# A change to a kernel

A Trainium2 kernel in raw Bass. Each change is traced through the code before it is run; then its result is given, and at the end why.

## The inputs

From the reference program:

~~~python
kernel_name = 'mk_perceiver_d2_seqx_r8_c82c2b'
~~~

The reference program's inputs, by name, type and shape:

~~~text
x: float32 [128, 32, 128]
ctx_768: float32 [128, 257, 96]
L0_xattn_Wq: float32 [128, 1024]
L0_xattn_Wk: float32 [96, 1024]
L0_xattn_Wv: float32 [96, 1024]
L0_xattn_Wo: float32 [1024, 128]
L0_xattn_bo: float32 [128]
L0_attn_Wq: float32 [128, 16, 64]
L0_attn_Wk: float32 [128, 16, 64]
L0_attn_Wv: float32 [128, 16, 64]
L0_attn_Wo: float32 [16, 64, 128]
L0_attn_proj: float32 [64, 64]
L0_attn_W1: float32 [128, 512]
L0_attn_b1: float32 [512]
L0_attn_W2: float32 [512, 128]
L0_attn_b2: float32 [128]
L0_attn_ln1_g: float32 [128]
L0_attn_ln1_b: float32 [128]
L0_attn_ln2_g: float32 [128]
L0_attn_ln2_b: float32 [128]
L0_ffn_gate_w: float32 [8, 128]
L0_ffn_w1: float32 [8, 128, 128]
L0_ffn_b1: float32 [8, 128]
L0_ffn_w2: float32 [8, 128, 128]
L0_ffn_b2: float32 [8, 128]
L0_ffn_w3: float32 [8, 128, 128]
L0_ffn_b3: float32 [8, 128]
L0_ffn_sw1: float32 [256, 128]
L0_ffn_sw2: float32 [256, 128]
L0_ffn_sw3: float32 [128, 256]
L1_xattn_q_w: float32 [128, 128]
L1_xattn_q_b: float32 [128]
L1_xattn_kv_w: float32 [96, 256]
L1_xattn_kv_b: float32 [256]
L1_xattn_proj_w: float32 [128, 128]
L1_xattn_proj_b: float32 [128]
L1_attn_Wq: float32 [128, 128]
L1_attn_Wk: float32 [128, 128]
L1_attn_Wv: float32 [128, 128]
L1_attn_Wo: float32 [128, 128]
L1_attn_bo: float32 [128]
L1_ffn_gate_w: float32 [32, 128]
L1_ffn_expert_gate: float32 [32, 64, 128]
L1_ffn_expert_up: float32 [32, 64, 128]
L1_ffn_expert_down: float32 [32, 128, 64]
L1_ffn_shared_gate_w: float32 [64, 128]
L1_ffn_shared_up_w: float32 [64, 128]
L1_ffn_shared_down_w: float32 [128, 64]
~~~

## The kernel

This version passes the check below. Parts that the changes do not touch are left out, as marked.

~~~python
from contextlib import ExitStack
import numpy as np
import concourse.bass as bass
from concourse import mybir
F32 = mybir.dt.float32
F32R = mybir.dt.float32r
ACT = mybir.ActivationFunctionType
ALU = mybir.AluOpType
AX = mybir.AxisListType
B, N, D = 128, 32, 128
P = 128
T = B * N // P
SEQ = P // N
C, CA = 96, 97
NK = 257
H = 16
# ... lines 17 to 24 left out
E0, E1 = 8, 32
# ... lines 26 to 31 left out
        sb = lambda n, s: ctx.enter_context(nc.sbuf_tensor(n, s, F32))
# ... lines 33 to 41 left out
        self.ps = ctx.enter_context(nc.psum_tensor("ps", [P, 8, 512], F32))
    def sem(self, name):
        self.sems.append(self.nc.alloc_semaphore(name))
        return self.sems[-1]
# ... lines 46 to 78 left out
def stage_xattn(nc, k, w, ctx_q, ctx_k, ctx_l, last_mask, scratch, next_loads, x_dram, ident):
    name = "l0"
    with ExitStack() as ctx:
        sb = lambda n, s: ctx.enter_context(nc.sbuf_tensor(f"{name}_{n}", s, F32))
        sem = lambda n: k.sem(f"{name}_{n}")
        ps = k.ps
# ... lines 85 to 114 left out
        S_B, W_B = 0, 4
        Q_B, Y_B, X_B = S_B, W_B, W_B + 1
# ... lines 117 to 126 left out
        counted, next_in, lp_ok, lp_set, lt_ok = sem("counted"), sem("next_in"), sem("lp_ok"), sem("lp_set"), sem("lt_ok")
# ... lines 128 to 140 left out
        def _(sp):
# ... lines 142 to 180 left out
            for t in range(2, early_tiles):
                load_next(t, t % 2)
                for dst, src in next_loads[few * (t - 2):few * (t - 1)]:
                    sp.dma_start(dst[:], src).then_inc(next_in, 16)
# ... lines 185 to 187 left out
            sp.wait_ge(next_in, 16 * len(next_loads))
        @block.tensor
        def _(pe):
            def turn_x(t):
                pe.wait_ge(xn_ok, t + 1)
                nc.tensor.transpose(ps[:, X_B, 0:P], xn[:, :], k.ident[:, :]).then_inc(xt_mm, 1)
# ... lines 194 to 332 left out
        def _(dve):
            def turned(t):
                dve.wait_ge(xt_mm, t + 1)
                nc.vector.tensor_copy(xnT[:, :], ps[:, X_B, 0:P]).then_inc(xt_sb, 1)
# ... lines 337 to 492 left out
        def _(pool):
            def normal(u, b, j, again):
# ... lines 495 to 497 left out
                nc.gpsimd.tensor_tensor(pn[:, b % 2, :, :], probs[:, b % 2, :, 0:NK - 1],
                                        rden[:, b, :, None].to_broadcast([P, HG, NK - 1]), ALU.mult).then_inc(norm_ok, 1)
                nc.gpsimd.tensor_tensor(last_p[:, j, HG * b:HG * b + HG], probs[:, b % 2, :, NK - 1], rden[:, b, :],
                                        ALU.mult).then_inc(lp_ok, 1)
            def spread_last(t, j):
                pool.wait_ge(lt_ok, t + 1)
                nc.gpsimd.tensor_tensor(last_bd[:, j, :, :], last_pT[:, None, :].to_broadcast([P, SEQ, N]),
                                        last_m[:, :, None].to_broadcast([P, SEQ, N]), ALU.mult).then_inc(last_ok, 1)
# ... lines 506 to 515 left out
def heads_weights(nc, ctx, w, ctx_t, ctx_l, last_mask):
    sizes = {"ka": [CA, D], "va": [CA, D], "wq": [P, D], "wo": [P, D], "hm4": [P, HG], "head_mask": [P, H], "qb": [P, 1]}
    sb = lambda n, size: ctx.enter_context(nc.sbuf_tensor(f"l1_{n}", size, F32))
    bufs = {n: sb(n, size) for n, size in sizes.items()}
# ... lines 520 to 525 stand in the diff
    with ExitStack() as ctx:
        sb = lambda n, s: ctx.enter_context(nc.sbuf_tensor(f"{name}_{n}", s, F32))
        sem = lambda n: k.sem(f"{name}_{n}")
        ps = k.ps
        scale = DH1 ** -0.5
        ka, va, wq, wo, hm4, hm, qb, ctxl, last_m, ctxT = [bufs[n] for n in (
            "ka", "va", "wq", "wo", "hm4", "head_mask", "qb", "ctxl", "last_m", "ctxT")]
# ... lines 533 to 537 left out
        K_W, V_AT = NK - 1, NK
        kv = sb("kv", [P, 2, SEQ, 2 * NK])
# ... lines 540 to 550 left out
        S_B, T_B, KV_B, O_B = 0, 4, 6, 7
# ... lines 552 to 558 left out
        cleared, lp_set, w_out, lw_in, next_in = sem("cleared"), sem("lp_set"), sem("w_out"), sem("lw_in"), sem("next_in")
# ... lines 560 to 570 left out
        def _(sp):
# ... lines 572 to 588 left out
            for dst, src in next_loads:
                sp.dma_start(dst[:], src).then_inc(next_in, 16)
# ... lines 591 to 594 left out
            sp.wait_ge(next_in, 16 * len(next_loads))
# ... lines 596 to 711 left out
        def _(dve):
# ... lines 713 to 765 left out
            nc.vector.tensor_tensor(wohm[:, :, :], wo[:, None, :].to_broadcast([P, H, D]),
                                    hm[:, :, None].to_broadcast([P, H, D]), ALU.mult).then_inc(masked, 1)
# ... lines 768 to 779 left out
        def _(act):
# ... lines 781 to 783 left out
            def turned(t):
                act.wait_ge(xt_mm, t + 1)
                nc.scalar.copy(xnT[:, :], ps[:, T_B, X_AT:X_AT + P]).then_inc(xt_sb, 1)
# ... lines 787 to 796 left out
            def store_kv(v, b, j):
                act.wait_ge(kv_mm, v + 1)
                both = kv[:, j, b, 0:2 * NK].rearrange("p (a c) -> p a c", c=NK)[:, :, 0:K_W]
                nc.scalar.copy(both, ps[:, KV_B, :].rearrange("p (a c) -> p a c", a=2)).then_inc(kv_sb, 1)
            def store_o(v, b, j):
                act.wait_ge(o_mm, v + 1)
                nc.scalar.copy(oT[:, j, :, b, :], ps[:, O_B, 0:P].rearrange("p (h n) -> p h n", h=HG)).then_inc(o_sb, 1)
# ... lines 804 to 820 left out
            nc.scalar.copy(vlast[:, :], ps[:, T_B + 1, 0:B]).then_inc(v_ok, 1)
            act.wait_ge(made, 2)
            nc.scalar.copy(klast[:, :], ps[:, O_B, 0:B]).then_inc(v_ok, 1)
# ... lines 824 to 838 left out
        def _(pool):
            def last_keys(t, j):
                nc.gpsimd.tensor_copy(kv[:, j, :, K_W:NK], klast[:, bass.ds(SEQ * t, SEQ)][:, :, None]).then_inc(kl_ok, 1)
            def spread(t, j):
                pool.wait_ge(q_sb, t + 1)
                shape = [P, SEQ, HG, N]
                nc.gpsimd.tensor_tensor(qbd[:, j, :, :, :],
                                        qT[:, :].rearrange("p (b n) -> p b n", b=SEQ)[:, :, None, :].to_broadcast(shape),
                                        hm4[:, None, :, None].to_broadcast(shape), ALU.mult).then_inc(qbd_ok, 1)
# ... lines 848 to 854 left out
            def spread_last(t):
                pool.wait_ge(lt_ok, t + 1)
                nc.gpsimd.tensor_tensor(last_bd[:, :, :], last_pT[:, None, :].to_broadcast([P, SEQ, N]),
                                        last_m[:, :, None].to_broadcast([P, SEQ, N]), ALU.mult).then_inc(last_ok, 1)
# ... lines 859 to 874 left out
def performer_weights(nc, ctx, w):
# ... lines 876 to 879 left out
    bufs = {n: ctx.enter_context(nc.sbuf_tensor(f"enc_{n}", size, F32)) for n, size in sizes.items()}
    return bufs, [(bufs[n], w[n]) for n in sizes]
def stage_performer(nc, k, bufs, kept):
    dn = float(DH0) ** -0.25
    with ExitStack() as ctx:
        sb = lambda n, s: ctx.enter_context(nc.sbuf_tensor(f"enc_{n}", s, F32))
        ps = k.ps
# ... lines 887 to 890 left out
        with ExitStack() as att:
            sb = lambda n, s: att.enter_context(nc.sbuf_tensor(f"enc_{n}", s, F32))
            sbr = lambda n, s: att.enter_context(nc.sbuf_tensor(f"enc_{n}", s, F32R))
# ... lines 894 to 896 left out
            xs = sbr("xs", [P, T, 2, P])
            shift = sb("shift", [P, T])
            W_Q, W_DQ, W_K, W_DK, W_V = range(5)
            NG = T // 4
# ... lines 901 to 917 left out
            ones, allmax = sb("ones", [1, P]), sb("allmax", [1, 1])
# ... lines 919 to 921 left out
            NH = len(held)
            stored, back = [sem(f"stored{n}") for n in range(NH)], [sem(f"back{n}") for n in range(2)]
# ... lines 924 to 928 left out
            X_B, PAIRS = 6, (0, 4, 2)
# ... lines 930 to 935 left out
            heads = lambda ap: ap.rearrange("p (h d) -> p h d", h=H)
# ... lines 937 to 1088 left out
            def _(act):
# ... lines 1090 to 1139 left out
                def turned(g):
# ... lines 1141 to 1143 left out
                    nc.scalar.copy(xf[:, g % 2, :], ps[:, X_B + g % 2, :]).then_inc(xf_ok, 1)
# ... lines 1145 to 1167 left out
            def _(dve):
                def diagonal(out, sq, ready, done, t):
                    dve.wait_ge(ready, t + 1)
                    nc.vector.tensor_reduce(out[:, :], heads(sq[:, :]), AX.X, ALU.add).then_inc(done, 1)
                def largest_q(t):
                    dve.wait_ge(dq_mm, t + 1)
                    nc.vector.tensor_reduce(mx[:, :], heads(both(BC)), AX.X, ALU.max).then_inc(mx_ok, 1)
# ... lines 1175 to 1177 left out
                def exponent_q(t, j):
                    dve.wait_ge(cc_ok, t + 1)
                    nc.vector.tensor_tensor(heads(eq[:, j, :]), heads(both(BC)),
                                            cc[:, :, None].to_broadcast([P, H, DH0]), ALU.subtract).then_inc(sub_ok, 1)
                def exponent_k(t, j, turns):
                    dve.wait_ge(back[j], 16 * turns)
                    dve.wait_ge(dk_ok, t + 1)
                    nc.vector.tensor_tensor(heads(ek[:, :]), heads(dash[:, j, :]),
                                            dk[:, :, None].to_broadcast([P, H, DH0]), ALU.subtract).then_inc(subk_ok, 1)
                def softened(t):
# ... lines 1188 to 1192 left out
                    nc.vector.tensor_tensor(by_par(pr[:, :, :]), s_all,
                                            by_par(rden[:, :, None]).to_broadcast([P, 2, 8, N]), ALU.mult).then_inc(p_ok, 1)
# ... lines 1195 to 1233 left out
                nc.vector.memset(ones[:, :], 1.0).then_inc(one_ok, 1)
# ... lines 1235 to 1255 left out
            def _(pool):
# ... lines 1257 to 1268 left out
                def halve_weights(n, w, src):
                    nc.gpsimd.tensor_copy(wide[:, 2 * w, :], src[:, :]).then_inc(halves, 1)
# ... lines 1271 to 1278 left out
        with ExitStack() as net:
            sb = lambda n, s: net.enter_context(nc.sbuf_tensor(f"net_{n}", s, F32))
            sem = lambda n: k.sem(f"net_{n}")
            PART = 4
            NG = T // PART
            w1g, cols = sb("w1g", [P, FF]), bufs["cols"]
            up_bias, down_bias, b1p = sb("up_bias", [P, NF]), sb("down_bias", [P, NF]), sb("b1p", [P, NF])
            ones = sb("ones", [P, P])
# ... lines 1287 to 1290 left out
            f4, neg_half, part = sb("f4", [P, 2, PART, D]), sb("neg_half", [P, PART]), sb("part", [P, 5, PART])
# ... lines 1292 to 1296 left out
            T_B, U_B, Y_B = 0, 2, 6
# ... lines 1298 to 1303 left out
            def _(pe):
# ... lines 1305 to 1309 left out
                def up(g, j, c, reused):
                    if reused:
                        pe.wait_ge(h_ok, NF * g + c - NF + 1)
                    nc.tensor.matmul(ps[:, U_B + c, :], w1g[:, c * P:c * P + P], nT[:, j, :], start=True,
                                     stop=True).then_inc(up_mm, 1)
# ... lines 1315 to 1354 left out
            def _(dve):
                nc.vector.memset(ones[:, :], 1.0).then_inc(set_ok, 1)
# ... lines 1357 to 1380 left out
                def variances(g):
# ... lines 1382 to 1388 left out
                    nc.vector.tensor_tensor(part[:, 2, :], col(2), col(5), ALU.add).then_inc(p_ok, 1)
# ... lines 1390 to 1433 left out
            def _(act):
# ... lines 1435 to 1444 left out
                def turned(g, j):
                    act.wait_ge(tr_mm, g + 1)
                    nc.scalar.copy(nT[:, j, :], ps[:, T_B + j, :]).then_inc(tr_ok, 1)
# ... lines 1448 to 1477 left out
            def _(pool):
                wide = [P, PART, D]
                def base(g, j):
                    pool.wait_ge(n_ok, PART * g + PART)
                    r, xs = part_of(res, g), part_of(k.x, g)
# ... lines 1483 to 1486 left out
                    nc.gpsimd.tensor_tensor(r, r, row[:, None, :].to_broadcast(wide), ALU.add).then_inc(base_ok, 1)
                    nc.gpsimd.tensor_tensor(xs, xs, rows[:, 4:5, :].to_broadcast(wide), ALU.add).then_inc(xb_ok, 1)
# ... lines 1489 to 1501 left out
                def added(g, j):
                    pool.wait_ge(fa_ok, g + 1)
                    n, xs = f4[:, j, :, :], part_of(k.x, g)
                    nc.gpsimd.tensor_tensor(n, n, rows[:, 3:4, :].to_broadcast(wide), ALU.mult).then_inc(g_ok, 1)
                    pool.wait_ge(g_ok, g + 1)
                    pool.wait_ge(xb_ok, g + 1)
                    nc.gpsimd.tensor_tensor(xs, n, xs, ALU.add).then_inc(x_ok, 1)
# ... lines 1509 to 1515 left out
def ranked_mask(nc, dve, count, s, gt, eq, lower, mask, n, keep, base):
# ... lines 1517 to 1521 left out
    nc.vector.tensor_tensor(eq, eq, lower[:, None, :, :].to_broadcast(shape), ALU.mult).then_inc(count, 1)
# ... lines 1523 to 1529 left out
def router_logits(nc, k, ctx, name, gate, gate_in, n_experts, logits, sb, sem):
    xn, xnT = sb("xn_r", [P, 2, D]), sb("xnT_r", [P, 2, P])
    xn_ok, xt_mm, xt_sb, lg_mm = sem("xn_ok_r"), sem("xt_mm_r"), sem("xt_sb_r"), sem("lg_mm")
    ps = k.ps
# ... lines 1534 to 1549 left out
    def scalar(act):
        with act.Fori(0, T // 2) as i:
            for j in range(2):
                act.wait_ge(xt_mm, 2 * i + j + 3)
# ... lines 1554 to 1560 stand in the diff
    with ExitStack() as ctx:
        sb = lambda n, s: ctx.enter_context(nc.sbuf_tensor(f"m0_{n}", s, F32))
        sbr = lambda n, s: ctx.enter_context(nc.sbuf_tensor(f"m0_{n}", s, F32R))
        sem = lambda n: k.sem(f"m0_{n}")
        ps = k.ps
        gate, lower = sb("gate", [P, E0]), sb("lower", [P, E0, E0])
        w1, w2, w3 = sb("w1", [P, ED]), sb("w2", [P, ED]), sb("w3", [P, ED])
        bcols = sb("bcols", [P, 3, E0])
        sw12, sw3 = sb("sw12", [P, 4 * P]), sb("sw3", [P, 2, D])
        wide = sbr("wide", [P, 4, ED])
        xn4, xf = sb("xn4", [P, 2, 4, D]), sb("xf", [P, T, P])
# ... lines 1572 to 1594 stand in the diff
        four = lambda b: ps[:, b, :].rearrange("p (t q) -> p t q", t=4)
        shared_no = lambda v: 2 * (v // UNITS) + SHARED.index(v % UNITS)
        is_shared = lambda v: v % UNITS in SHARED
        expert_no = lambda v: E0 * (v // UNITS) + v % UNITS - sum(s < v % UNITS for s in SHARED)
        unit_of = lambda n: [v for v in range(UNITS) if not is_shared(v)][n % E0] + UNITS * (n // E0)
        block = ctx.enter_context(nc.Block())
        @block.sync
        def _(sp):
            sp.dma_start(gate[:, :], w["gate"]).then_inc(g_in, 16)
            sp.dma_start(lower[:, :, :], w["lower"]).then_inc(g_in, 16)
            for dst, src in loads:
# ... lines 1606 to 1624 stand in the diff
            def route(g):
                pe.wait_ge(xf_ok, g + 1)
                for n in range(4):
                    t = 4 * g + n
                    last = nc.tensor.matmul(ps[:, L_B if g else FIRST_B, t * E0:t * E0 + E0], xf[:, t, :], gate[:, :],
                                            start=True, stop=True)
                last.then_inc(lg_mm, 1)
            def turn_gains(g, bank):
# ... lines 1633 to 1638 stand in the diff
                for n in range(4):
                    last = nc.tensor.transpose(ps[0:2 * E0, bank, n * P:n * P + P], comb[:, g % 2, n, :], k.ident[:, :])
                last.then_inc(ct_mm, 1)
            def up(v):
                g, b = v // UNITS, v % 2
                if v > 1:
                    pe.wait_ge(act_ok, v - 1)
                    if is_shared(v - 2):
                        pe.wait_ge(sh_ok, shared_no(v - 2) + 1)
                    else:
                        pe.wait_ge(g3_ok, expert_no(v - 2) + 1)
                if is_shared(v):
                    c = SHARED.index(v % UNITS)
                    pe.wait_ge(xl_ok, g + 1)
                    pe.nop(nofuse=True)
                    for half, done in ((0, g_mm), (1, u_mm)):
                        at_c = (2 * half + c) * P
                        product(nc, ps[:, 2 * half + b, :], [sw_wide[:, m, at_c:at_c + P] for m in range(2)],
                                [xg[:, g % 2, m, :] for m in range(2)]).then_inc(done, 1)
                else:
                    n = expert_no(v)
                    e = n % E0
                    pe.wait_ge(lo_ok, n + 1)
                    pe.nop(nofuse=True)
                    for half, done in ((0, g_mm), (1, u_mm)):
                        product(nc, ps[:, 2 * half + b, :], [wide[:, 2 * half + m, e * P:e * P + P] for m in range(2)],
                                [xs[:, n % 3, m, :] for m in range(2)]).then_inc(done, 1)
            def down(v):
                g = v // UNITS
                if is_shared(v):
                    c = SHARED.index(v % UNITS)
                    pe.wait_ge(sh_ok, shared_no(v) + 1)
                    if c == 0:
                        pe.wait_ge(ct_ok, min(g + 2, NG))
# ... lines 1673 to 1675 left out
                    for n in range(4):
                        last = nc.tensor.matmul(ps[:, ACC + g % 2, n * P:n * P + D], hh[:, v % 3, n * P:n * P + P],
                                                sw3[:, c, :], start=c + n == 0, stop=False)
                    last.then_inc(dn_mm, 1)
                else:
                    n = expert_no(v)
                    e = n % E0
# ... lines 1683 to 1685 left out
                    nc.tensor.matmul(ps[:, X2 + n % 2, :], w2[:, e * D:e * D + D], hh[:, v % 3, :],
                                     start=True, stop=True).then_inc(dn_mm, 1)
            def subtract_consts(g):
# ... lines 1689 to 1695 stand in the diff
                for n in range(4):
                    last = nc.tensor.matmul(ps[:, ACC + g % 2, n * P:n * P + D], acc[:, g % 2, n * P:n * P + P], k.ident[:, :],
                                            start=False, stop=n == 3)
                last.then_inc(at_mm, 1)
            def consts():
                pe.wait_ge(ba_ok, 1)
                for e in range(E0):
                    last = nc.tensor.matmul(ps[:, ACC + 1, e * E0:e * E0 + E0], w2[:, e * D:e * D + D], b1_act[:, :],
                                            start=True, stop=True)
                last.then_inc(c_mm, 1)
            def turn_consts():
                pe.wait_ge(c_ok, 2)
                nc.tensor.transpose(ps[0:E0, ACC + 1, 0:P], const[:, :], k.ident[:, :]).then_inc(constT_mm, 1)
            pe.wait_ge(g_in, 32)
            for g in range(NG):
# ... lines 1711 to 1713 left out
                pe.wait_ge(xa_ok, g + 1)
                for n in range(4):
                    last = nc.tensor.transpose(ps[:, X_B + g % 2, n * P:n * P + P], xn4[:, g % 2, n, :], k.ident[:, :])
# ... lines 1717 to 1723 stand in the diff
            pe.wait_ge(w_in, LOADED)
# ... lines 1725 to 1733 stand in the diff
                    subtract_consts(g - 1)
# ... lines 1735 to 1746 stand in the diff
            turn_back(NG - 1)
        @block.scalar
        def _(act):
# ... lines 1750 to 1757 left out
            def turned(g):
                act.wait_ge(xt_mm, g + 1)
                nc.scalar.copy(xf[:, 4 * g:4 * g + 4, :], four(X_B + g % 2)).then_inc(xf_ok, 1)
            def weights_high():
                act.wait_ge(w_in, LOADED)
                for n, src in enumerate((w1, w3)):
                    nc.scalar.copy(wide[:, 2 * n, :], src[:, :]).then_inc(wh_ok, 1)
                nc.scalar.copy(sw_wide[:, 0, :], sw12[:, :]).then_inc(wh_ok, 1)
            def input_high(g):
                if g > 1:
                    act.wait_ge(u_mm, UNITS * (g - 1))
# ... lines 1769 to 1783 stand in the diff
                    act.wait_ge(dn_mm, v - 2)
                from_up = ps[:, H1 + v % 2, :]
                if is_shared(v):
                    nc.scalar.activation(hh[:, v % 3, :], from_up, ACT.Silu).then_inc(act_ok, 1)
                else:
                    n = expert_no(v)
                    e = n % E0
                    nc.scalar.activation(hh[:, v % 3, :], from_up, ACT.Silu, bias=bcols[:, 0, e:e + 1]).then_inc(act_ok, 1)
                    act.wait_ge(u_mm, v + 1)
                    if n > 3:
                        act.wait_ge(y_ok, n - 3)
                    nc.scalar.activation(g3[:, n % 4, :], ps[:, X3 + v % 2, :], ACT.Identity,
                                         bias=bcols[:, 2, e:e + 1]).then_inc(g3_ok, 1)
# ... lines 1797 to 1799 left out
            for g in range(NG):
                if g < NG - 1:
                    normal(g + 1)
                turned(g)
# ... lines 1804 to 1831 stand in the diff
                if g > 1:
                    dve.wait_ge(xt_mm, g - 1)
                for n in (0, 1):
                    last = normalise(nc, k, xn4[:, g % 2, n, :], 4 * g + n)
                last.then_inc(xv_ok, 1)
            shape = [P, 4, E0, E0]
            def centred(t0, t1, bank, s):
                broad = [P, t1 - t0, E0]
                logits = ps[:, bank, t0 * E0:t1 * E0].rearrange("p (t e) -> p t e", e=E0)
                dve.wait_ge(lg_mm, t1 // 4)
                nc.vector.tensor_reduce(mx[:, t0:t1], logits, AX.X, ALU.max).then_inc(s, 1)
                dve.wait_ge(s, 1)
                nc.vector.tensor_tensor(lg[:, t0:t1, :], logits, mx[:, t0:t1, None].to_broadcast(broad),
                                        ALU.subtract).then_inc(s, 1)
            def scored(t0, t1, s, done):
# ... lines 1847 to 1851 left out
                nc.vector.tensor_tensor(lg[:, t0:t1, :], lg[:, t0:t1, :],
                                        mx[:, t0:t1, None].to_broadcast([P, t1 - t0, E0]), ALU.mult).then_inc(s, 1)
            def rank(g, part):
                base = RANK_OPS * g
                scores = lg[:, 4 * g:4 * g + 4, :]
                if part == 0:
                    if g == 0:
                        dve.wait_ge(st0, 5)
                        dve.wait_ge(g_in, 32)
                    elif g == 1:
                        dve.wait_ge(st, 5)
                    mine, other = scores[:, :, :, None], scores[:, :, None, :]
                    nc.vector.tensor_tensor(gt[:, :, :, :], other.to_broadcast(shape), mine.to_broadcast(shape),
                                            ALU.is_gt).then_inc(rk, 1)
                    nc.vector.tensor_tensor(eq[:, :, :, :], other.to_broadcast(shape), mine.to_broadcast(shape),
                                            ALU.is_equal).then_inc(rk, 1)
                elif part == 1:
                    dve.wait_ge(rk, base + 2)
                    nc.vector.tensor_tensor(eq[:, :, :, :], eq[:, :, :, :], lower[:, None, :, :].to_broadcast(shape),
                                            ALU.mult).then_inc(rk, 1)
                elif part == 2:
                    dve.wait_ge(rk, base + 3)
                    nc.vector.tensor_tensor(gt[:, :, :, :], gt[:, :, :, :], eq[:, :, :, :], ALU.add).then_inc(rk, 1)
                elif part == 3:
                    dve.wait_ge(rk, base + 4)
                    nc.vector.tensor_reduce(mask[:, :, :], gt[:, :, :, :], AX.X, ALU.add).then_inc(rk, 1)
                else:
                    dve.wait_ge(rk, base + 5)
                    if g > 1:
                        dve.wait_ge(ct_mm, g - 1)
                    nc.vector.tensor_scalar(comb[:, g % 2, :, 0:E0], mask[:, :, :], 2.0, 1.0, ALU.is_lt,
                                            ALU.subtract).then_inc(cb_ok, 1)
                    nc.vector.scalar_tensor_tensor(comb[:, g % 2, :, E0:2 * E0], mask[:, :, :], 2.0, scores, ALU.is_lt,
# ... lines 1885 to 1891 stand in the diff
                nc.vector.tensor_tensor(xg[:, g % 2, 1, :], turned_in(g), xg[:, g % 2, 0, :].bitcast(F32),
                                        ALU.subtract).then_inc(xl_ok, 1)
            def shared(v):
# ... lines 1895 to 1898 left out
            def weighed(v):
                n = expert_no(v)
                g, e = n // E0, n % E0
                dve.wait_ge(dn_mm, v + 1)
# ... lines 1903 to 1935 left out
            for g in range(NG - 1):
                normal(g + 1)
                if g == 1:
                    centred(0, 4, FIRST_B, st0)
                if g == 2:
                    scored(0, 4, st0, ex0_ok)
                    rank(0, 0)
                    rank(0, 1)
# ... lines 1944 to 1952 stand in the diff
                if v + 2 < NV and not is_shared(v + 2):
                    low(expert_no(v + 2))
                if is_shared(v):
                    shared(v)
                if v > 1 and not is_shared(v - 2):
# ... lines 1958 to 1963 left out
                    out(g - 1)
                if i == 5 and g:
                    count(g - 1)
# ... lines 1967 to 1979 stand in the diff
        @block.gpsimd
        def _(pool):
# ... lines 1982 to 1991 stand in the diff
                    m = n - g - 1
                    pool.wait_ge(y_ok, n + 1)
                    if m:
                        pool.wait_ge(acc_ok, m)
                    nc.gpsimd.tensor_tensor(acc[:, g % 2, :], acc[:, g % 2, :], yb[:, m % 3, :], ALU.add).then_inc(acc_ok, 1)
            def weights_low(n, src):
# ... lines 1998 to 2015 stand in the diff
    sizes = [(n, [P, D]) for n in ("wq", "wk", "wv", "wo", "bo")] + [("alibi", [P, H, N]), ("hm4", [P, HG])]
    bufs = [ctx.enter_context(nc.sbuf_tensor(f"al_{n}", size, F32)) for n, size in sizes]
    return bufs, [(b, w[n]) for b, (n, size) in zip(bufs, sizes)]
def moe1_weights(nc, ctx, w):
    cols = (E1 + 1) * I1
    sizes = {"wg": [P, cols], "wu": [P, cols], "wd": [P, E1 // 2 + 1, D], "gate": [P, E1], "lower": [P, 8, 8]}
    bufs = {n: ctx.enter_context(nc.sbuf_tensor(f"m1_{n}", size, F32)) for n, size in sizes.items()}
    loads = [(bufs[n], w[n]) for n in sizes]
    bufs["wide"] = ctx.enter_context(nc.sbuf_tensor("m1_wide", [P, 4, cols], F32R))
    return bufs, loads
def stage_alibi(nc, k, bufs, moe, next_loads):
    with ExitStack() as ctx:
        sb = lambda n, s: ctx.enter_context(nc.sbuf_tensor(f"al_{n}", s, F32))
        sem = lambda n: k.sem(f"al_{n}")
        ps = k.ps
# ... lines 2031 to 2033 left out
        next_in, wh_ok = sem("next_in"), sem("wh_ok")
        DA = DH1 + 1
# ... lines 2036 to 2049 left out
        S_B, KQ_B, V_B, O_B, X_B = 0, 4, 5, 6, 7
# ... lines 2051 to 2068 left out
        def part(n):
            return n // 2, slice(HALF * (n % 2), HALF * (n % 2) + HALF)
        @block.sync
        def _(sp):
            for dst, src in next_loads:
                sp.dma_start(dst[:], src).then_inc(next_in, 16)
            sp.wait_ge(next_in, 16 * len(next_loads))
        @block.tensor
        def _(pe):
# ... lines 2078 to 2110 left out
            def step(t, j, has):
# ... lines 2112 to 2118 left out
                if has(3):
                    pe.wait_ge(xn_ok, t + 4)
                    nc.tensor.transpose(ps[:, X_B, 0:P], xn[:, :], k.ident[:, :]).then_inc(xt_mm, 1)
# ... lines 2122 to 2129 left out
                if has(-1):
# ... lines 2131 to 2133 left out
                    nc.tensor.matmul(ps[:, X_B, W_AT:W_AT + D], aT[:, :], wo[:, :], start=True, stop=True).then_inc(wo_mm, 1)
# ... lines 2135 to 2140 left out
        def _(act):
# ... lines 2142 to 2144 left out
            def step(t, j, has):
                if has(3):
                    act.wait_ge(xt_mm, t + 4)
                if has(-1):
                    act.wait_ge(at_mm, t)
                    nc.scalar.copy(aT[:, :], ps[:, X_B, A_AT:A_AT + P]).then_inc(at_ok, 1)
                if has(3):
                    nc.scalar.copy(xnT[:, 1 - j, :], ps[:, X_B, 0:P]).then_inc(xt_sb, 1)
# ... lines 2153 to 2156 left out
                if has(2):
                    act.wait_ge(kq_mm, t + 3)
                    nc.scalar.copy(kq[:, :, :], ps[:, KQ_B, 0:2 * P].rearrange("p (a q) -> p a q", a=2)).then_inc(kq_ok, 1)
# ... lines 2160 to 2164 left out
                if not has(4) and has(0):
                    m, cols = part(t + 4 - T)
                    if t == T - 4:
                        act.wait_ge(next_in, 16 * len(next_loads))
                    nc.scalar.copy(wide[:, 2 * m, cols], raw[m][:, cols]).then_inc(wh_ok, 1)
# ... lines 2170 to 2175 left out
        def _(dve):
# ... lines 2177 to 2189 left out
            def residual(t):
# ... lines 2191 to 2193 left out
                nc.vector.tensor_tensor(xt, ps[:, X_B, W_AT:W_AT + D], xt, ALU.add).then_inc(x_ok, 1)
# ... lines 2195 to 2202 left out
            def divide(t):
                dve.wait_ge(o_mm, t + 1)
                src = ps[:, O_B, 0:H * DA].rearrange("p (h d) -> p h d", h=H)
                nc.vector.reciprocal(rec[:, :, None], src[:, :, DH1:DA]).then_inc(rec_ok, 1)
# ... lines 2207 to 2240 left out
def stage_moe1(nc, k, bufs, out_dram, comb_d):
    NX, NG, NCH, RANK_OPS = E1 + 1, T // 4, E1 // 2 + 1, 14
    NV, TURN_AT, LAG = NG * NCH, 10, 2
    BLOCKS = [(0, 2), (2, 6), (6, 12), (12, NCH)]
    with ExitStack() as ctx:
        sb = lambda n, s: ctx.enter_context(nc.sbuf_tensor(f"m1_{n}", s, F32))
        sbr = lambda n, s: ctx.enter_context(nc.sbuf_tensor(f"m1_{n}", s, F32R))
        sem = lambda n: k.sem(f"m1_{n}")
        ps = k.ps
        wd, wide, gate, lower = [bufs[n] for n in ("wd", "wide", "gate", "lower")]
        xs = sbr("xs", [P, T, 2, P])
# ... lines 2252 to 2258 left out
        comb, ct, cb = sb("comb", [P, T, NX]), sb("ct", [NX, 512]), sb("cb", [P, NCH, 512])
# ... lines 2260 to 2262 left out
        (g_mm, u_mm, sg_ok, hh_ok, h_ok, dn_mm, cb_ok, ct_mm, ct_ok, ct_out, x_ok, stored) = [sem(n) for n in (
            "g_mm u_mm sg_ok hh_ok h_ok dn_mm cb_ok ct_mm ct_ok ct_out x_ok stored").split()]
        back = [sem(f"back{n}") for n in range(len(BLOCKS))]
        GU_B, CT_B, ACC = 0, 4, 6
        X_B, L_B, FIRST_B = 0, 2, 5
        turned_in = lambda g: xf[:, 4 * g:4 * g + 4, :]
# ... lines 2269 to 2275 left out
        def _(sp):
            by_tile = out_dram.rearrange("(t p) d -> p t d", p=P)
            pairs = comb_d[0:E1, :].rearrange("(c two) n -> two c n", two=2)
            def keep(g):
                sp.wait_ge(ct_ok, g + 1)
                sp.dma_start(comb_d[:, 512 * g:512 * g + 512], ct[:, :]).then_inc(ct_out, 16)
                sp.wait_ge(ct_out, 16 * g + 16)
            def spread(g, n):
                a, b = BLOCKS[n]
                whole = min(b, NCH - 1)
                if g:
                    sp.wait_ge(h_ok, NCH * (g - 1) + b)
                for two in range(2):
                    src = pairs[two, a:whole, 512 * g:512 * g + 512]
                    sp.dma_start(cb[I1 * two:I1 * two + I1, a:whole, :],
                                 src[None, :, :].to_broadcast([I1, whole - a, 512])).then_inc(back[n], 16)
                if b > whole:
                    src = comb_d[E1:NX, 512 * g:512 * g + 512]
                    sp.dma_start(cb[0:I1, whole, :], src.to_broadcast([I1, 512])).then_inc(back[n], 16)
# ... lines 2295 to 2306 left out
        def _(pe):
# ... lines 2308 to 2314 left out
            def turn_combined(g):
                pe.wait_ge(cb_ok, g + 1)
                if g:
                    pe.wait_ge(ct_ok, g)
# ... lines 2319 to 2322 left out
            def up(v, g, c):
                rows, b = rows_of(c), GU_B + 2 * (v % 2)
                if c == 0:
                    pe.wait_ge(xl_ok, g + 1)
                if v > 1:
                    pe.wait_ge(hh_ok, v - 1)
                pe.nop(nofuse=True)
                for half, done in ((0, g_mm), (1, u_mm)):
                    product(nc, ps[0:rows, b + half, :], [wide[:, 2 * half + m, c * P:c * P + rows] for m in range(2)],
                            [group(m, g) for m in range(2)]).then_inc(done, 1)
            def down(v, g, c):
# ... lines 2334 to 2341 left out
                last.then_inc(dn_mm, 1)
# ... lines 2343 to 2369 left out
        def _(act):
# ... lines 2371 to 2378 left out
            def turned(g):
                act.wait_ge(xt_mm, g + 1)
                nc.scalar.copy(turned_in(g), four(X_B + g % 2)).then_inc(xf_ok, 1)
# ... lines 2382 to 2385 left out
            def combined_out(g):
                act.wait_ge(ct_mm, g + 1)
                if g:
                    act.wait_ge(ct_out, 16 * g)
                nc.scalar.copy(ct[:, :], ps[0:NX, CT_B, :]).then_inc(ct_ok, 1)
# ... lines 2391 to 2414 left out
        def _(dve):
# ... lines 2416 to 2425 left out
            def rank(g, part):
# ... lines 2427 to 2449 left out
                elif part == 5:
                    dve.wait_ge(rk, base + 7)
                    nc.vector.tensor_tensor(by_eight(ms[:, :, :]), by_eight(of(sc)),
                                            gm[:, :, :, None].to_broadcast([P, 4, 8, 4]), ALU.mult).then_inc(rk, 1)
# ... lines 2454 to 2480 left out
            def up(v, g, c):
                rows = rows_of(c)
                dve.wait_ge(sg_ok, v + 1)
                dve.wait_ge(u_mm, v + 1)
                if v > 2:
                    dve.wait_ge(dn_mm, v - 2)
                nc.vector.tensor_tensor(hh[0:rows, v % 3, :], ps[0:rows, GU_B + 2 * (v % 2) + 1, :], sg[0:rows, v % 2, :],
                                        ALU.mult).then_inc(hh_ok, 1)
            def out(g):
                dve.wait_ge(dn_mm, NCH * g + NCH)
# ... lines 2491 to 2493 left out
            nc.vector.memset(comb[:, :, E1:NX], 1.0).then_inc(ones_ok, 1)
# ... lines 2495 to 2519 left out
        def _(pool):
            def high(g):
                pool.wait_ge(xf_ok, g + 1)
                nc.gpsimd.tensor_copy(group(0, g), turned_in(g)).then_inc(xh_ok, 1)
            def weigh(v, g, c):
                rows, n = rows_of(c), block_of(c)
                pool.wait_ge(hh_ok, v + 1)
                pool.wait_ge(back[n], 16 * (3 if n == len(BLOCKS) - 1 else 2) * (g + 1))
                if v and (c == 0 or c == NCH - 1):
                    pool.wait_ge(h_ok, v)
                h = hh[0:rows, v % 3, :]
                nc.gpsimd.tensor_tensor(h, h, cb[0:rows, c, :], ALU.mult).then_inc(h_ok, 1)
            for g in range(NG):
                high(g)
            for v, g, c in units:
                weigh(v, g, c)
def program(nc, d, out, scratch, kept, combined):
    with ExitStack() as ctx:
        k = Core(nc, ctx)
        with ExitStack() as layer0:
            enc, enc_loads = performer_weights(nc, layer0, {n[2:]: a for n, a in d.items() if n.startswith("e_")})
            stage_xattn(nc, k, {n[3:]: a for n, a in d.items() if n.startswith("a0_")},
                        d["ctx_q"], d["ctx_k"], d["ctx_l"], d["last_mask1"], scratch, enc_loads, d["x"], d["ident"])
            stage_performer(nc, k, enc, kept)
        k.clear_sems()
# ... lines 2545 to 2552 stand in the diff
            stage_alibi(nc, k, al, moe, moe_loads)
            stage_moe1(nc, k, moe, out, combined)
def layout(v):
# ... lines 2556 to 2559 left out
    ca = np.concatenate([c, np.ones((B, NK, 1), f)], axis=2).reshape(T, SEQ, NK, CA)
    ctx_t = ca.transpose(0, 3, 1, 2).reshape(T, CA, SEQ * NK)[:, :C]
    ctx_q = np.tile(ctx_t.reshape(T, NQ, N, SEQ * NK).transpose(0, 2, 1, 3), (1, HG, 1, 1)).reshape(T, P, NQ * SEQ * NK)
    ctx_k = ca[:, :, :256, :C].reshape(T, SEQ, 8, N, C).transpose(0, 3, 1, 2, 4).reshape(T, N, SEQ * 8 * C)
    ctx_k = np.tile(ctx_k, (1, HG, 1))
    ctx_l = ca[:, :, 256].reshape(B, CA).T
# ... lines 2566 to 2570 left out
    d["a0_wkT"] = two(pad(np.asarray(v["L0_xattn_Wk"]).T))
    d["a0_wvT"] = two(pad(np.asarray(v["L0_xattn_Wv"]).T))
    d["a0_wo"] = two(np.asarray(v["L0_xattn_Wo"]))
# ... lines 2574 to 2579 stand in the diff
    d["a1_hm4"] = np.tile(np.repeat(np.eye(HG, dtype=f), DH1, axis=0), (HG, 1))
    d["a1_qb"] = np.asarray(v["L1_xattn_q_b"])[:, None]
    d["a1_bo"] = np.tile(np.asarray(v["L1_xattn_proj_b"])[None, None], (1, T, 1))
    d["last_mask1"] = last_mask.copy()
# ... lines 2584 to 2596 left out
    up = lambda n: np.asarray(v[n]).transpose(2, 0, 1).reshape(D, -1)
# ... lines 2598 to 2620 left out
def kernel(**inputs):
# ... lines 2622 to 2630 left out
    combined = nc.dram_tensor("combined", (E1 + 1, B * N), F32, kind="Internal").ap()
# ... lines 2632 to 2634 left out
~~~

## The check

Each version is built for the chip and then run in the instruction-level simulator with its race detector on. The run must end, and the outputs must be finite and agree with the reference within bounds. A version can fail by a data race, a semaphore race, a deadlock, NaN or inf, wrong values, a read of memory that it has not written, or a refusal by the build. The simulator fills memory that was never written with NaN and refuses most reads of bytes that still belong to an earlier tile.

## Change 1, to the kernel above

~~~diff
--- before.py
+++ after.py
@@ -520,6 +520,7 @@
     bufs["ctxl"], bufs["last_m"], bufs["ctxT"] = sb("ctxl", [CA, B]), sb("last_m", [P, SEQ]), sb("ctxT", [CA, 3, SEQ * NK])
     loads = [(bufs[n], w[n]) for n in sizes] + [(bufs["ctxl"], ctx_l), (bufs["last_m"], last_mask)]
     loads += [(bufs["ctxT"][0:C, j, :], ctx_t[t]) for t, j in ((0, 2), (1, 1))]
+    loads += [(bufs["ctxT"][C:CA, :, :], w["ones"])]
     return bufs, loads
 def stage_heads(nc, k, w, bufs, ctx_t, scratch, next_loads):
     name = "l1"
@@ -1554,7 +1555,7 @@
                 act.wait_ge(lg_mm, 2 * i + j + 1)
                 nc.scalar.copy(xnT[:, j, :], ps[:, j, 0:P]).then_inc(xt_sb, 1)
     return tensor, vector, scalar, lg_mm
-def stage_moe0(nc, k, w, next_loads, next_ones, gains_d):
+def stage_moe0(nc, k, w, next_loads, gains_d):
     ED, NG, UNITS = E0 * D, T // 4, 10
     NV, RANK_OPS = NG * UNITS, 5
     SHARED = (4, 9)
@@ -1572,23 +1573,23 @@
         shift, mx = sb("shift", [P, T]), sb("mx", [P, T])
         lg = sb("lg", [P, T, E0])
         gt, eq, mask = sb("gt", [P, 4, E0, E0]), sb("eq", [P, 4, E0, E0]), sb("mask", [P, 4, E0])
-        comb, ct, cb = sb("comb", [P, 2, 4, 2 * E0]), sb("ct", [2 * E0, 2, 512]), sb("cb", [P, 2, E0, 512])
+        comb, ct, cb = sb("comb", [P, 2, 4, 2 * E0]), sb("ct", [2 * E0, 3, 512]), sb("cb", [P, 2, E0, 512])
         b1_act, const, const_T = sb("b1_act", [P, E0]), sb("const", [P, E0]), sb("const_T", [E0, D])
         sw_wide, xg = sbr("sw_wide", [P, 2, 4 * P]), sbr("xg", [P, 2, 2, 512])
         xh_ok, xl_ok = sem("xh_ok"), sem("xl_ok")
-        xw, xs = sb("xw", [P, 3, 512]), sbr("xs", [P, 3, 2, 512])
+        xw, xs = sb("xw", [P, 4, 512]), sbr("xs", [P, 3, 2, 512])
         hh, g3 = sb("hh", [P, 3, 512]), sb("g3", [P, 4, 512])
         yb, acc = sb("yb", [P, 3, 512]), sb("acc", [P, 2, 512])
         (g_in, w_in, ln, sh_set, xv_ok, xa_ok, xt_mm, xf_ok, lg_mm, st0, ex0_ok, st, ex_ok, rk) = [
             sem(n) for n in "g_in w_in ln sh_set xv_ok xa_ok xt_mm xf_ok lg_mm st0 ex0_ok st ex_ok rk".split()]
         wh_ok, wl_ok, ba_ok, c_mm, c_ok, ct_ready = [sem(n) for n in "wh_ok wl_ok ba_ok c_mm c_ok ct_ready".split()]
-        constT_mm, next_in, row_ok = sem("constT_mm"), sem("next_in"), sem("row_ok")
+        constT_mm, next_in = sem("constT_mm"), sem("next_in")
         cb_ok, ct_mm, ct_ok, ct_out = sem("cb_ok"), sem("ct_mm"), sem("ct_ok"), sem("ct_out")
-        back = [sem("back0"), sem("back1")]
+        back = [sem(f"back{n}") for n in range(4)]
         (xw_ok, hi_ok, lo_ok, g_mm, u_mm, act_ok, g3_ok, sh_ok, dn_mm, y_ok, acc_ok, at_mm, x_ok) = [sem(n) for n in (
             "xw_ok hi_ok lo_ok g_mm u_mm act_ok g3_ok sh_ok dn_mm y_ok acc_ok at_mm x_ok").split()]
         H1, X3, X2, ACC = 0, 2, 4, 6
-        X_B, L_B, FIRST_B = 0, 2, 3
+        X_B, L_B, FIRST_B = 0, X2 + 1, X2
         loads = [(w1, w["w1"]), (w3, w["w3"]), (bcols, w["bcols"]), (sw12, w["sw12"]), (w2, w["w2"]), (sw3, w["sw3"])]
         LOADED = 16 * len(loads)
         turned_in = lambda g: xf[:, 4 * g:4 * g + 4, :].rearrange("p t q -> p (t q)")
@@ -1606,19 +1607,19 @@
                 sp.dma_start(dst[:], src).then_inc(w_in, 16)
             def spread(g):
                 sp.wait_ge(ct_ok, g + 1)
-                sp.dma_start(gains_d[0:E0, 512 * g:512 * g + 512], ct[E0:2 * E0, g % 2, :]).then_inc(ct_out, 16)
+                sp.dma_start(gains_d[0:E0, 512 * g:512 * g + 512], ct[E0:2 * E0, g % 3, :]).then_inc(ct_out, 16)
                 sp.wait_ge(ct_out, 16 * g + 16)
                 if g > 1:
                     sp.wait_ge(xw_ok, E0 * (g - 1))
-                for n in range(2):
-                    src = gains_d[4 * n:4 * n + 4, 512 * g:512 * g + 512]
-                    sp.dma_start(cb[:, g % 2, 4 * n:4 * n + 4, :],
-                                 src[None, :, :].to_broadcast([P, 4, 512])).then_inc(back[n], 16)
-            spread(0)
-            for dst, src in next_loads:
-                sp.dma_start(dst[:], src).then_inc(next_in, 16)
-            for g in range(1, NG):
+                for n in range(4):
+                    src = gains_d[2 * n:2 * n + 2, 512 * g:512 * g + 512]
+                    sp.dma_start(cb[:, g % 2, 2 * n:2 * n + 2, :],
+                                 src[None, :, :].to_broadcast([P, 2, 512])).then_inc(back[n], 16)
+            for g in range(NG):
                 spread(g)
+                if g == 1:
+                    for dst, src in next_loads:
+                        sp.dma_start(dst[:], src).then_inc(next_in, 16)
             sp.wait_ge(next_in, 16 * len(next_loads))
         @block.tensor
         def _(pe):
@@ -1633,6 +1634,8 @@
                 pe.wait_ge(cb_ok, 2 * g + 2)
                 if g:
                     pe.wait_ge(ct_ok, g)
+                if g == 2:
+                    pe.wait_ge(ct_ready, 1)
                 if g > 2:
                     pe.wait_ge(x_ok, g - 2)
                 pe.nop(nofuse=True)
@@ -1689,7 +1692,7 @@
                 if g == 0:
                     pe.wait_ge(ct_ready, 1)
                 for n in range(4):
-                    nc.tensor.matmul(ps[:, ACC + g % 2, n * P:n * P + D], ct[0:E0, g % 2, n * P:n * P + P], const_T[:, :],
+                    nc.tensor.matmul(ps[:, ACC + g % 2, n * P:n * P + D], ct[0:E0, g % 3, n * P:n * P + P], const_T[:, :],
                                      start=False, stop=False)
             def turn_back(g):
                 pe.wait_ge(acc_ok, (E0 - 1) * (g + 1))
@@ -1717,7 +1720,7 @@
                 last.then_inc(xt_mm, 1)
                 if g:
                     route(g - 1)
-                if g == 5:
+                if g == 3:
                     turn_gains(0, ACC)
             route(NG - 1)
             pe.wait_ge(xf_ok, NG)
@@ -1725,9 +1728,10 @@
             pe.wait_ge(wl_ok, 3)
             for v in range(NV):
                 g, i = v // UNITS, v % UNITS
-                if v < 2:
+                up(v)
+                if v == 2:
+                    pe.wait_ge(st0, 2)
                     pe.wait_ge(st, 2)
-                up(v)
                 if v > 1:
                     down(v - 2)
                 if i == 1 and g:
@@ -1735,12 +1739,14 @@
                 if i == 3 and g:
                     turn_back(g - 1)
                 if g == 0:
-                    if i == 2:
+                    if i == 3:
                         consts()
-                    if i == 4:
+                    if i == 5:
                         turn_consts()
-                if i == (2 if g else 3) and g < NG - 1:
-                    turn_gains(g + 1, ACC + g % 2)
+                if g == 0 and i == 2:
+                    turn_gains(1, ACC)
+                if i == 9 and g < NG - 2:
+                    turn_gains(g + 2, ACC + (g + 1) % 2)
             down(NV - 2)
             down(NV - 1)
             subtract_consts(NG - 1)
@@ -1769,15 +1775,15 @@
                 nc.scalar.copy(xg[:, g % 2, 0, :], turned_in(g)).then_inc(xh_ok, 1)
             def gains_out(g):
                 act.wait_ge(ct_mm, g + 1)
-                if g > 1:
-                    act.wait_ge(ct_out, 16 * g - 16)
-                    act.wait_ge(dn_mm, UNITS * (g - 1) + 1)
-                nc.scalar.copy(ct[:, g % 2, :], ps[0:2 * E0, ACC + max(g - 1, 0) % 2, :]).then_inc(ct_ok, 1)
+                if g > 2:
+                    act.wait_ge(ct_out, 16 * g - 32)
+                    act.wait_ge(dn_mm, UNITS * (g - 2) + 3)
+                nc.scalar.copy(ct[:, g % 3, :], ps[0:2 * E0, ACC + max(g - 1, 0) % 2, :]).then_inc(ct_ok, 1)
             def high(n):
                 act.wait_ge(xw_ok, n + 1)
                 if n > 2:
                     act.wait_ge(u_mm, unit_of(n - 3) + 1)
-                nc.scalar.copy(xs[:, n % 3, 0, :], xw[:, n % 3, :]).then_inc(hi_ok, 1)
+                nc.scalar.copy(xs[:, n % 3, 0, :], xw[:, n % 4, :]).then_inc(hi_ok, 1)
             def activated(v):
                 act.wait_ge(g_mm, v + 1)
                 if v > 2:
@@ -1804,28 +1810,30 @@
                 if g == 1:
                     act.wait_ge(st0, 2)
                     nc.scalar.activation(lg[:, 0:4, :], lg[:, 0:4, :], ACT.Exp).then_inc(ex0_ok, 1)
-                if g == 3:
+                if g == 2:
                     weights_high()
-                if g == 5:
+                if g == 4:
                     gains_out(0)
+            high(0)
+            high(1)
             act.wait_ge(st, 2)
             nc.scalar.activation(lg[:, 4:T, :], lg[:, 4:T, :], ACT.Exp).then_inc(ex_ok, 1)
+            input_high(0)
             nc.scalar.activation(b1_act[:, :], bcols[:, 0, :], ACT.Silu).then_inc(ba_ok, 1)
-            high(0)
-            high(1)
-            input_high(0)
             for v in range(NV):
                 g, i = v // UNITS, v % UNITS
-                if i == 7 and g < NG - 1:
-                    input_high(g + 1)
+                activated(v)
                 if v + 2 < NV and not is_shared(v + 2):
                     high(expert_no(v + 2))
-                activated(v)
-                if i == (3 if g else 4) and g < NG - 1:
-                    gains_out(g + 1)
                 if v == 6:
                     act.wait_ge(constT_mm, 1)
                     nc.scalar.copy(const_T[:, :], ps[0:E0, ACC + 1, 0:P]).then_inc(ct_ready, 1)
+                if v == 2:
+                    gains_out(1)
+                if i == 9 and g < NG - 2:
+                    gains_out(g + 2)
+                if i == 7 and g < NG - 1:
+                    input_high(g + 1)
         @block.vector
         def _(dve):
             def normal(g):
@@ -1885,7 +1893,7 @@
                                                    ALU.mult).then_inc(cb_ok, 1)
             def low(n):
                 dve.wait_ge(hi_ok, n + 1)
-                nc.vector.tensor_tensor(xs[:, n % 3, 1, :], xw[:, n % 3, :], xs[:, n % 3, 0, :].bitcast(F32),
+                nc.vector.tensor_tensor(xs[:, n % 3, 1, :], xw[:, n % 4, :], xs[:, n % 3, 0, :].bitcast(F32),
                                         ALU.subtract).then_inc(lo_ok, 1)
             def input_low(g):
                 dve.wait_ge(xh_ok, g + 1)
@@ -1944,9 +1952,9 @@
                 if g == 3:
                     for part in (2, 3, 4):
                         rank(0, part)
-            centred(4, T, L_B, st)
             low(0)
             low(1)
+            centred(4, T, L_B, st)
             scored(4, T, st, ex_ok)
             for v in range(NV):
                 g, i = v // UNITS, v % UNITS
@@ -1967,13 +1975,14 @@
                 if g == 0:
                     if i == 0:
                         rank(1, 0)
+                        rank(1, 1)
                     if i == 1:
-                        for part in (1, 2, 3, 4):
+                        for part in (2, 3, 4):
                             rank(1, part)
-                    if i == 3:
+                    if i == 4:
                         consts()
-                if i > 4 and g < NG - 2:
-                    rank(g + 2, i - 5)
+                if 2 < i < 8 and g < NG - 2:
+                    rank(g + 2, i - 3)
             weighed(NV - 2)
             out(NG - 1)
             count(NG - 1)
@@ -1982,10 +1991,10 @@
             def weigh(n):
                 g, e = n // E0, n % E0
                 pool.wait_ge(xf_ok, g + 1)
-                pool.wait_ge(back[e // 4], 16 * g + 16)
-                if n > 2:
-                    pool.wait_ge(lo_ok, n - 2)
-                nc.gpsimd.tensor_tensor(xw[:, n % 3, :], turned_in(g), cb[:, g % 2, e, :], ALU.mult).then_inc(xw_ok, 1)
+                pool.wait_ge(back[e // 2], 16 * g + 16)
+                if n > 3:
+                    pool.wait_ge(lo_ok, n - 3)
+                nc.gpsimd.tensor_tensor(xw[:, n % 4, :], turned_in(g), cb[:, g % 2, e, :], ALU.mult).then_inc(xw_ok, 1)
             def summed(n):
                 g, e = n // E0, n % E0
                 if e:
@@ -1998,18 +2007,16 @@
                 pool.wait_ge(wh_ok, n + 1)
                 nc.gpsimd.tensor_tensor(wide[:, 2 * n + 1, :], src[:, :], wide[:, 2 * n, :].bitcast(F32),
                                         ALU.subtract).then_inc(wl_ok, 1)
-            nc.gpsimd.memset(next_ones, 1.0).then_inc(row_ok, 1)
-            pool.wait_ge(row_ok, 1)
             for n, src in enumerate((w1, w3)):
                 weights_low(n, src)
             pool.wait_ge(wh_ok, 3)
             nc.gpsimd.tensor_tensor(sw_wide[:, 1, :], sw12[:, :], sw_wide[:, 0, :].bitcast(F32),
                                     ALU.subtract).then_inc(wl_ok, 1)
-            for n in range(3):
+            for n in range(4):
                 weigh(n)
             for v in range(NV + 3):
-                if v + 3 < NV and not is_shared(v + 3) and expert_no(v + 3) > 2:
-                    weigh(expert_no(v + 3))
+                if v + 4 < NV and not is_shared(v + 4) and expert_no(v + 4) > 3:
+                    weigh(expert_no(v + 4))
                 if v > 2 and not is_shared(v - 3):
                     summed(expert_no(v - 3))
 def alibi_weights(nc, ctx, w):
@@ -2545,8 +2552,7 @@
         with ExitStack() as layer1:
             heads, heads_loads = heads_weights(nc, layer1, {n[3:]: a for n, a in d.items() if n.startswith("a1_")},
                                                d["ctx_t"], d["ctx_l"], d["last_mask1"])
-            stage_moe0(nc, k, {n[2:]: a for n, a in d.items() if n.startswith("m_")}, heads_loads, heads["ctxT"][C:CA, :, :],
-                       combined)
+            stage_moe0(nc, k, {n[2:]: a for n, a in d.items() if n.startswith("m_")}, heads_loads, combined)
             al, al_loads = alibi_weights(nc, layer1, {n[2:]: a for n, a in d.items() if n.startswith("s_")})
             stage_heads(nc, k, {n[3:]: a for n, a in d.items() if n.startswith("a1_")}, heads, d["ctx_t"], scratch, al_loads)
             moe, moe_loads = moe1_weights(nc, layer1, {n[2:]: a for n, a in d.items() if n.startswith("g_")})
@@ -2574,6 +2580,7 @@
     d["a0_bo"] = np.tile(np.asarray(v["L0_xattn_bo"])[None, None], (1, T, 1))
     kv = np.concatenate([np.asarray(v["L1_xattn_kv_w"]), np.asarray(v["L1_xattn_kv_b"])[None]], axis=0)
     d["a1_ka"], d["a1_va"] = kv[:, :D], kv[:, D:]
+    d["a1_ones"] = np.ones((1, 3, SEQ * NK), f)
     d["a1_wq"] = np.asarray(v["L1_xattn_q_w"])
     d["a1_wo"] = np.asarray(v["L1_xattn_proj_w"])
     d["a1_head_mask"] = np.repeat(np.eye(H, dtype=f), DH1, axis=0)
~~~

### Trace

1. Hunks in order.
   - `heads_weights`: a load of `w["ones"]` into `ctxT[C:CA]`.
   - `stage_moe0`: loses `next_ones`.
   - Buffers: `ct` has 3 slots, `xw` has 4, `back` has 4 semaphores. `L_B`, `FIRST_B` move to banks 5 and 4, and `row_ok` goes.
   - SP: `spread` sends four pieces of 2 gains; `next_loads` go after `spread(1)`.
   - PE: `turn_gains` gets a `ct_ready` wait and new places; the `st` wait moves to v=2; consts run at i=3 and 5.
   - ACT: `gains_out`, `high`, `input_high` are reordered.
   - DVE: `low(0)`, `low(1)` precede `centred`; ranks run at i=3..7.
   - Pool: the memset goes, and `weigh` runs four units ahead.
   - Host: `a1_ones` is added.

2. Who writes the ones row? `d["a1_ones"]` is (1, 3, SEQ*NK). After `n[3:]` its name is `ones`, and the destination `ctxT[96:97, :, :]` has that shape. It is in `loads`, so SP's `16 * len(next_loads)` counts it. The removed memset covered the same row, and the other ctxT loads cover rows 0..95. Closed.

3. Banks 4 and 5. `route(0)` writes bank 4 and `route(1..7)` write bank 5; DVE reads both in `centred`. Bank 4 or 5 is next written by `down(0)` at PE v=2, after `pe.wait_ge(st0, 2)` and `pe.wait_ge(st, 2)`. Each second increment is the subtraction, the last logit read. `up(0)` and `up(1)` use banks 0..3, whose transposes are covered by `pe.wait_ge(xf_ok, NG)`. Closed.

4. Does the prologue deadlock? PE g=3 waits in `turn_gains(0, ACC)` for `cb_ok` 2, from DVE g=3 after `normal(4)`, which needs `xt_mm` 3; PE has already issued its fourth. ACT copies gains at g=4. SP spreads, Pool weighs 0..3, ACT runs `high(0)`, `high(1)`, and DVE runs `low(0)`, `low(1)`. DVE then runs `centred`, giving `st` 2, and ACT's Exp gives `ex_ok`. No cycle appears.

5. ACC banks. `turn_gains(1, ACC)` at v=2 follows `ct_ok` 1, so bank 6 has been emptied. `down(4)` restarts bank 6 after `ct_ok` 2. Bank 7 holds consts at v=3, their transpose at v=5, and the gains of group 2 at v=9 after `ct_ready` 1. In general `turn_gains(g+2)` waits `x_ok` g, which is `out(g-1)`, the bank's last reader. The next group's first shared product waits `ct_ok` g+3. For g=6 and 7 the `min` gives 8, the final count. Closed.

6. `ct` with three slots. `gains_out(3)` writes slot 0. It waits `ct_out` 16, which is the store of group 0, and `dn_mm` 13. `subtract_consts(0)` is issued at PE v=11, before `down(10)`; matmuls complete in program order, so `dn_mm` 11 already covers it. The last one, g=7, waits `ct_out` 80 (group 4's store) and `dn_mm` 53, past `subtract_consts(4)` at v=51. Closed.

7. `xw` with four slots. `weigh(4)` waits `lo_ok` 1, and `low(0)` follows `hi_ok` 1, so both readers of slot 0 are done. `weigh(63)` waits `lo_ok` 60, `low(59)`, the same slot 3. Pool's loop skips experts 0..3, already issued, and starts with expert 4 at v=1. Closed.

8. Ranks. `rank(1, 0..1)` run at v=0, parts 2..4 at v=1, `rank(2, 0)` at v=3. Base 5 gives waits 7, 8, 9, 10, matching five increments per group. `rank(2, 4)` at i=7 waits `ct_mm` 1 before reusing comb slot 0. PE waits for it only at i=9. No hang is seen.

9. The `back` semaphores. Each `spread(g)` adds 16 to each of `back[0..3]`, and `weigh` uses `pool.wait_ge(back[e // 2], 16 * g + 16)`. Can the increments of `spread(1)` reach `back[2]` before those of `spread(0)` are known complete? SP reaches them after `ct_ok` 2 and `ct_out` 32; for g=1 the `xw_ok` wait is skipped. SP never waits on `back`.

10. What does `ct_ok` 2 imply? It comes from ACT at v=2: `activated(2)`, no `high` since unit 4 is shared, then `gains_out(1)`. ACT has passed `high(3)`, so `xw_ok` is 4. `weigh(0..3)` waited only for `back[0]` and `back[1]`. The first waiter on `back[2]` is `weigh(4)`, at Pool v=1, and on `back[3]` it is `weigh(6)`, at Pool v=3. ACT's `high(4)` runs at v=3, after `gains_out(1)`. The PE side adds `up(2)` (`lo_ok` 3) and `cb_ok` 4, neither passing through `weigh(4)`.

11. Does the SP queue or the store of `ct` close it? The Trainium skill's DMA page says completion is not FIFO per issuing engine, and that two DMAs in flight on one semaphore can let a wait pass before the first has landed. `ct_out` 32 proves the gains store landed, not the earlier broadcasts. So `back[2] >= 16` can be met by a mix of increments from groups 0 and 1, and `weigh(4)` could read `cb[:, 0, 4, :]` early.

12. Old placement for comparison. `gains_out(1)` ran at ACT v=4, after `high(4)` at v=3, which needed `weigh(4)` and so `back[1]` 16; `weigh(0)` covered `back[0]`. Later groups ran it at i=3 after `high` of expert 4 of that group. Both semaphores were thus observed before the next spread. The new placement removes that chain.

13. Middle and last trips. `spread(2)` needs `ct_ok` 3 from ACT v=9, after `high(9)` (`xw_ok` 10). That observes `back[0]` 32 only; `xw_ok` 8 covers group 0. `back[1..3]` of group 1 stay unobserved. `spread(7)` follows ACT v=59 and `high(49)`, again only `back[0]` of group 6. `cb` itself alternates and `xw_ok` 8(g-1) guards its reuse, so no write-over-read is added.

14. Remaining places. `input_high(g+1)` at i=7 waits `u_mm` 10g, met. `consts()` on PE at v=3, DVE at v=4 and `turn_consts` at v=5 are in order. ACT `activated(v)` before `high(v+2)` needs only `up(v)`. The net growth of `ct` and `xw` is about 4 KiB per partition and the total cannot be formed from the printed lines.

15. Weighing: banks, slots and liveness hold. The unordered thing is the pair of increments on `back[2]` and `back[3]` between consecutive spreads. It lies in the dependency structure whatever the timing, and a detector that tracks increments against waits would name it first. Values would probably be right in a timed run, since the earlier broadcast usually lands well before. The forecast is a semaphore race.

Verdict before the run: it fails with a semaphore race (chance of passing: 17 in 100).

### Result

The version failed with a semaphore race.

~~~text
SemaphoreRace: SP (I-7074) increments semaphore 130:m0_back2 from 16 to 32 and is not ordered after Pool (I-9872)'s wait for it >= 16, which can be met by SP (I-7067) (incremented it to 16) and also by this update: on hardware the wait may pass after either.
~~~

## Trying a fix

Steps 9 to 11 found it: `m0_back2` is `back[2]`; SP I-7067 is a `spread(0)` broadcast, SP I-7074 its `spread(1)` successor, and Pool I-9872 `weigh(4)`'s wait for 16. A wait in `spread` must separate successive increments on all four semaphores, covering step 13 too.

~~~diff
--- before.py
+++ after.py
@@ -1613,4 +1613,6 @@
                     sp.wait_ge(xw_ok, E0 * (g - 1))
                 for n in range(4):
+                    if g:
+                        sp.wait_ge(back[n], 16 * g)
                     src = gains_d[2 * n:2 * n + 2, 512 * g:512 * g + 512]
                     sp.dma_start(cb[:, g % 2, 2 * n:2 * n + 2, :],
~~~

SP now issues group g's broadcast on `back[n]` only after that semaphore holds 16 * g, so its increment follows those that Pool's wait for group g - 1 counted. Each earlier broadcast is already issued and depends on nothing later, so no cycle is added. No buffer or count changes. The remaining risk is a second fault that the race hid in later groups; the `ct`, `xw` and bank reuse recounts without one. Chance of passing: 86 in 100.

The patched version passed the check.

The pass confirms that SP's wait in `spread` closes the race, with the earlier start kept; the patched version was not run on a chip. It cures the fault: each broadcast now follows the full landing of the previous one on its semaphore, which gives up their overlap. The cause's "all four semaphores" is too wide: in each group `high` of its second expert already orders `back[0]`.

## Why change 1 failed

For a wait for at least a count, an uncounted increment is safe when ordered after the wait or after the increments that the wait counted; SP's broadcast was after neither. Before the change, `high` of each group's expert 4 preceded the next `gains_out`, so Pool had waited on both semaphores. A chip could be harmed, since `weigh(4)`'s wait may pass before the first broadcast has landed, and it would then read its part of `cb` too early; this was not run on a chip.

The trace in hindsight. Step 15 is too narrow: `back[2]` and `back[3]` alone are the gap at `spread(1)`, but not at the later spreads. Step 14 does not name `act.wait_ge(y_ok, n - 3)` in `activated`. That wait seems to add nothing to `up(v)`, whose `lo_ok` comes from `low(n)`, after DVE's `weighed` of expert n - 4; the increment of `y_ok` and the call of `weighed` in the loop are in lines left out. Steps 10 and 11 decided it, and step 13 holds when recounted: the later groups had the gap on `back[1]` as well. The result settles the question of step 9. The points closed on banks, `ct` and `xw` stand in the patched version too, which passed in the simulator. Step 14 left the space total open, and the patched version built with the same buffers.

To carry over. When a change issues a producer's next round earlier, or splits its DMAs over more semaphores, check for each semaphore that the producer's next increment follows every consumer wait for the previous value, or the increments which that wait counted. A chain through one piece covers the pieces whose waits the consumer has passed by then, and says nothing of the pieces issued after them.
